# Tail combine of the GNN + MoE kernel: more row groups summed on the tensor engine, and a tighter combine schedule

A Trainium2 kernel in raw Bass, reviewed for correctness before it was run.

## The reference

~~~python
import numpy as np
import jax
import jax.numpy as jnp
def _softmax(x, axis=-1):
    return jax.nn.softmax(x, axis=axis)
def _gelu(x):
    return jax.nn.gelu(x, approximate=True)
def _silu(x):
    return jax.nn.silu(x)
def _sigmoid(x):
    return jax.nn.sigmoid(x)
def _layernorm(x, axis=-1, eps=1e-05):
    m = jnp.mean(x, axis=axis, keepdims=True)
    v = jnp.var(x, axis=axis, keepdims=True)
    return (x - m) / jnp.sqrt(v + eps)
def _scatter_add(tgt, idx, src, axis=0):
    return tgt.at[idx].add(src)
def _segment_sum(src, seg, n):
    return jax.ops.segment_sum(src, seg, n)
kernel_name = 'mk_adj_ffn_d1_adj_r2_ceec9e'
def setup_inputs(seed: int=0):
    np.random.seed(seed)
    _w = jnp.asarray
    def _rec_inputs():
        import jax
        import jax.numpy as jnp
        _gk = jax.random.key(seed)
        x = -0.0005207 + 1.001 * jax.random.normal(jax.random.fold_in(_gk, 1), (8192, 128), jnp.float32)
        _a = jax.random.bernoulli(jax.random.fold_in(_gk, 2), 0.00195312, (8192, 8192))
        _a = jnp.logical_or(_a, jnp.swapaxes(_a, -1, -2))
        _a = jnp.logical_or(_a, jnp.eye(8192, dtype=bool))
        _af = _a.astype(jnp.float32)
        _af = _af * jax.random.uniform(jax.random.fold_in(_gk, 3), (8192, 8192), jnp.float32, 0.05, 2.05)
        adj = _af
        return (x, adj)
    x, adj = _rec_inputs()
    def _L0_gnn_setup():
        import jax, jax.numpy as jnp
        import numpy as np
        N = 4096
        D = 128
        CUTOFF = 1.0
        MU = 1.0
        SIGMA = 0.5
        def sensitivity(r, mu, sigma):
            return jnp.exp(-(1.0 / r - 1.0 / mu) ** 2 / (2.0 * sigma * sigma))
        key = jax.random.key(seed)
        k_z, k_d, k_w = jax.random.split(key, 3)
        z = jax.random.normal(k_z, (N, D), dtype=jnp.float32)
        dist_matrix = jax.random.uniform(k_d, (N, N), dtype=jnp.float32) * 2.0 + 0.05
        W = jax.random.normal(k_w, (D, D), dtype=jnp.float32)
        B = jnp.zeros((D,), dtype=jnp.float32)
        return {'z': z, 'dist_matrix': dist_matrix, 'W': W, 'B': B}
    _L0_gnn_all = _L0_gnn_setup()
    _L0_gnn_in = {k: v for k, v in _L0_gnn_all.items() if k in ('W', 'B')}
    del _L0_gnn_all
    def _L0_ffn_setup():
        import jax, jax.numpy as jnp
        import numpy as np
        B, S, H, F, E, K = (8, 2048, 128, 256, 16, 2)
        EPS = 1e-05
        key = jax.random.key(seed)
        ks = jax.random.split(key, 9)
        sc = 0.02
        return {'x': jax.random.normal(ks[0], (B, S, H), dtype=jnp.float32), 'gate_w': jax.random.normal(ks[1], (H, E), dtype=jnp.float32) * sc, 'gate_b': jnp.zeros((E,), dtype=jnp.float32), 'w1': jax.random.normal(ks[2], (E, H, F), dtype=jnp.float32) * sc, 'b1': jnp.zeros((E, F), dtype=jnp.float32), 'w2': jax.random.normal(ks[3], (E, F, H), dtype=jnp.float32) * sc, 'b2': jnp.zeros((E, H), dtype=jnp.float32), 'gamma': jnp.ones((H,), dtype=jnp.float32), 'beta': jnp.zeros((H,), dtype=jnp.float32)}
    _L0_ffn_all = _L0_ffn_setup()
    _L0_ffn_in = {k: v for k, v in _L0_ffn_all.items() if k in ('gate_w', 'gate_b', 'w1', 'b1', 'w2', 'b2', 'gamma', 'beta')}
    del _L0_ffn_all
    return {'x': x, 'adj': adj, 'L0_gnn_W': _L0_gnn_in['W'], 'L0_gnn_B': _L0_gnn_in['B'], 'L0_ffn_gate_w': _L0_ffn_in['gate_w'], 'L0_ffn_gate_b': _L0_ffn_in['gate_b'], 'L0_ffn_w1': _L0_ffn_in['w1'], 'L0_ffn_b1': _L0_ffn_in['b1'], 'L0_ffn_w2': _L0_ffn_in['w2'], 'L0_ffn_b2': _L0_ffn_in['b2'], 'L0_ffn_gamma': _L0_ffn_in['gamma'], 'L0_ffn_beta': _L0_ffn_in['beta']}
def reference(x, adj, L0_gnn_W, L0_gnn_B, L0_ffn_gate_w, L0_ffn_gate_b, L0_ffn_w1, L0_ffn_b1, L0_ffn_w2, L0_ffn_b2, L0_ffn_gamma, L0_ffn_beta):
    import jax
    import jax.numpy as jnp
    def _L0_gnn_ref(z, dist_matrix, W, B):
        import jax, jax.numpy as jnp
        import numpy as np
        N = 4096
        D = 128
        CUTOFF = 1.0
        MU = 1.0
        SIGMA = 0.5
        def sensitivity(r, mu, sigma):
            return jnp.exp(-(1.0 / r - 1.0 / mu) ** 2 / (2.0 * sigma * sigma))
        msg = z @ W + B
        sens = sensitivity(dist_matrix, MU, SIGMA)
        weights = jnp.where(dist_matrix < CUTOFF, sens, 0.0)
        return weights @ msg
    def _L0_ffn_ref(x, gate_w, gate_b, w1, b1, w2, b2, gamma, beta):
        import jax, jax.numpy as jnp
        import numpy as np
        B, S, H, F, E, K = (8, 2048, 128, 256, 16, 2)
        EPS = 1e-05
        gate_logits = x @ gate_w + gate_b
        topk_vals, topk_idx = jax.lax.top_k(gate_logits, K)
        topk_w = jax.nn.softmax(topk_vals, axis=-1)
        h = jax.nn.relu(jnp.einsum('bsh,ehf->bsef', x, w1) + b1)
        expert_out = jnp.einsum('bsef,efh->bseh', h, w2) + b2
        sel = jnp.take_along_axis(expert_out, topk_idx[:, :, :, None], axis=2)
        moe = jnp.sum(topk_w[..., None] * sel, axis=2)
        y = x + moe
        mu = jnp.mean(y, axis=-1, keepdims=True)
        var = jnp.var(y, axis=-1, keepdims=True)
        return (y - mu) / jnp.sqrt(var + EPS) * gamma + beta
    x = x + _L0_gnn_ref(_layernorm(x, axis=-1), adj, L0_gnn_W, L0_gnn_B)
    x = x + _L0_ffn_ref(_layernorm(x, axis=-1)[None], L0_ffn_gate_w, L0_ffn_gate_b, L0_ffn_w1, L0_ffn_b1, L0_ffn_w2, L0_ffn_b2, L0_ffn_gamma, L0_ffn_beta)[0]
    return x
_drawn_inputs = setup_inputs
def setup_inputs(seed=0):
    import zlib
    import numpy as np
    out = dict(_drawn_inputs(seed))
    spreads = {'L0_gnn_B': (0.0, 0.335),
     'L0_ffn_gate_b': (0.0, 0.8),
     'L0_ffn_b1': (0.0, 2.0),
     'L0_ffn_b2': (0.0, 2.0),
     'L0_ffn_gamma': (1.0, 0.6),
     'L0_ffn_beta': (0.0, 0.8)}
    factors = {'L0_ffn_gate_w': 8.0, 'L0_ffn_w1': 8.0, 'L0_ffn_w2': 8.0}
    for name, (base, spread) in spreads.items():
        noise = np.random.default_rng([zlib.crc32(name.encode()), seed]).standard_normal(out[name].shape)
        drawn = base * np.exp(spread * noise) if base else spread * noise
        out[name] = jnp.asarray(drawn.astype(out[name].dtype))
    for name, factor in factors.items():
        out[name] = (out[name] * factor).astype(out[name].dtype)
    return out
~~~

## The kernel before

This version passed the check below.

Parts that the change does not touch are left out, as marked.

~~~python
import math
import concourse.bass as bass
from concourse import mybir
from contextlib import ExitStack
F32 = mybir.dt.float32
BF16 = mybir.dt.bfloat16
I32 = mybir.dt.int32
U32 = mybir.dt.uint32
ALU = mybir.AluOpType
ACT = mybir.ActivationFunctionType
AX = mybir.AxisListType
P = 128
EPS = 1e-5
TINY = 1e-18
PEAK = math.exp(-2.0)
def gnn_moe_kernel(nc, x, adj, gnn_w, gnn_b, gate_w, gate_b, w1, b1, w2, b2, gamma, beta, out):
    N, D = x.shape
    E, _, F = w1.shape
    FT = F // P
    K = 2
    TB = 4
    ROWS = TB * P
    GROUPS = N // ROWS
    JC = 512
    CHUNKS = N // JC
    RING = 8
    PAIRS = JC // (2 * P)
    PPG = CHUNKS * PAIRS
    STEPS = GROUPS * PPG
    WSLOTS = 3
    TSLOTS = 3
    X_PARTS = RING // 2
    BEHIND = 2
    PARTS_OF = GROUPS // X_PARTS
    SQUARE_LEAD, LOG_LEAD, MASK_LEAD, PAIR_LEAD = 2, 3, 4, 5
    assert PAIRS == 2 and CHUNKS % RING == 0 and RING % 2 == 0
    BATCHES = (10, 6)
    UR, UW = P, P
    WIDE = D + 1
    NOWHERE = K * N
    FIRST = [sum(BATCHES[:b]) for b in range(len(BATCHES) + 1)]
    assert FIRST[-1] == GROUPS
    REGION = [n * ROWS + UR for n in BATCHES]
    BASE = [sum(E * r + UR for r in REGION[:b]) for b in range(len(BATCHES) + 1)]
    UNITS = [K * n * ROWS // UR + E for n in BATCHES]
    UNIT0 = [sum(UNITS[:b]) for b in range(len(BATCHES) + 1)]
    NU = UNIT0[-1]
    MOST = max(UNITS)
    KB = K * TB
    B1, W2, B2 = 0, FT, FT + FT * D
    BLOB = B2 + D
# ... lines 52 to 54 left out
    rows_in = nc.dram_tensor("rows_in", [BASE[-1], WIDE], F32).ap()
    by_token = nc.dram_tensor("by_token", [K * N, D], F32).ap()
    by_token_v = by_token.rearrange("(g b p k) d -> p g b (k d)", b=TB, p=P, k=K)
    y_kept = nc.dram_tensor("y_kept", [GROUPS, P, TB * D], F32).ap()
    ctx = ExitStack()
    with ctx:
        def sb(name, shape, dt=F32):
            return ctx.enter_context(nc.sbuf_tensor(name, shape, dt))
        def sem(name):
            return ctx.enter_context(nc.semaphore(name))
# ... lines 65 to 74 left out
        beta_bc = sb("beta_bc", [P, D])
        ident = sb("ident", [P, P])
        ones = sb("ones", [P, P])
        before = sb("before", [P, P])
# ... lines 79 to 82 left out
        upto_e = sb("upto_e", [P, E, E])
        region0 = sb("region0", [P, len(BATCHES), E])
        unit_steps = sb("unit_steps", [P, max(BATCHES) * TB])
        unit_no = sb("unit_no", [1, MOST])
        y_wide = sb("y_wide", [P, K, TB, WIDE])
# ... lines 88 to 108 left out
        ed = sb("ed", [P, TB])
        share = sb("share", [P, N // P, K])
        hot = sb("hot", [P, K, TB, E])
        both = sb("both", [P, TB + 1, E], BF16)
# ... lines 113 to 119 left out
        nexts = sb("nexts", [P, E])
        ends = sb("ends", [1, len(BATCHES), E], I32)
        count = sb("count", [P, E])
        units_of = sb("units_of", [P, E])
# ... lines 124 to 126 left out
        work = sb("work", [P, MOST * E])
        e_tab = sb("e_tab", [1, NU], I32)
        r_tab = sb("r_tab", [1, NU], I32)
        EARLY_SLOTS, LATE_SLOTS, RIN, RT, HT, RO, BACK, ZS, FIN = 11, 8, 28, 4, 4, 12, 3, 4, 2
        SLOTS = EARLY_SLOTS + LATE_SLOTS
        T_BANKS, H_BANKS, O_BANKS = 2, 3, 2
        TURN_LEAD, HIDDEN_LEAD = 3, 2
        ring = chunk[:, :, :, :].rearrange("p r b j -> p (r b j)")
        spent = msg[:, :, :].rearrange("p n d -> p (n d)")
        def carve(start, n, width, of=None):
            of = ring if of is None else of
            return [of[:, start + i * width:start + (i + 1) * width] for i in range(n)]
        RO_AT = RIN * WIDE
        HALF = RING // 2 * TB * JC
        rin = carve(0, RIN, WIDE)
        rT = carve(0, RT, 2 * UR, spent)
        hT = carve(RT * 2 * UR, HT, 2 * F, spent)
        ro = carve(RO_AT, RO, D)
        LAST_FIRST = FIRST[-2]
        DIAGS_AT = RT * 2 * UR + HT * 2 * F
        IN_MSG = (N // P * D - DIAGS_AT) // P
        weights_flat = wT[:, :, :].rearrange("p w r -> p (w r)")
        diags = carve(DIAGS_AT, IN_MSG, P, spent) + carve(0, BATCHES[-1] * KB - IN_MSG, P, weights_flat)
        LATE_AT = HALF + BACK * KB * D + (ZS + FIN) * ROWS
        slots = carve(RO_AT + RO * D, EARLY_SLOTS, F) + carve(LATE_AT, LATE_SLOTS, F)
        assert RO_AT + RO * D + EARLY_SLOTS * F <= HALF and LATE_AT + LATE_SLOTS * F <= 2 * HALF
        back = [t.rearrange("p (b k d) -> p b k d", b=TB, k=K) for t in carve(HALF, BACK, KB * D)]
        zs = [t.rearrange("p (b d) -> p b d", b=TB) for t in carve(HALF + BACK * KB * D, ZS, ROWS)]
        fin = [t.rearrange("p (b d) -> p b d", b=TB) for t in carve(HALF + BACK * KB * D + ZS * ROWS, FIN, ROWS)]
        tp = [ctx.enter_context(nc.psum_tensor(f"tp{i}", [P, 2 * ROWS], F32)) for i in range(TSLOTS)]
        acc = ctx.enter_context(nc.psum_tensor("acc", [P, ROWS], F32))
        misc = ctx.enter_context(nc.psum_tensor("misc", [P, ROWS], F32))
        first, second, third = [tp[(STEPS - i) % TSLOTS] for i in (3, 2, 1)]
        t_bank = [first[:, i * ROWS:i * ROWS + 2 * UR] for i in range(T_BANKS)]
        h_bank = [second[:, 0:2 * F], second[:, ROWS:ROWS + 2 * F], third[:, 0:2 * F]]
        o_bank = [third[:, ROWS:ROWS + 2 * D], acc[:, 0:2 * D]]
        z_bank = [t.rearrange("p (b d) -> p b d", b=TB) for t in (misc[:, :], first[:, 0:ROWS])]
        loaded = [sem(f"chunk_loaded{i}") for i in range(RING)]
        gate_in = sem("gate_in")
        weights_in = sem("weights_in")
        x_in = sem("x_in")
# ... lines 168 to 217 left out
        back_free = sem("back_free")
        z_in = [sem(f"z_in{i}") for i in range(ZS)]
        fin_ready = sem("fin_ready")
        diag_ready = sem("diag_ready")
        z_full = sem("z_full")
        gamma_ok = sem("gamma_ok")
        stored = [sem(f"stored{i}") for i in range(FIN)]
        block = ctx.enter_context(nc.Block())
        AT_ONCE, AHEAD, SLOT_AHEAD = 16, 13, 16
        GATE_DMAS, EXPERT_DMAS = 4, 3 + FT
        POOL_CONSTS = 8 + len(BATCHES)
        GUESS_AT, SCATTER_AT = 7, 52
        CONSTS = POOL_CONSTS + 3
        MASKS16 = 2
        MISC = 4
        SETUP_MISC = 2
        def batch_of(u):
            return max(b for b in range(len(BATCHES)) if UNIT0[b] <= u)
        GATE_PACE = 2
        TABLE_AT, PADS_AT = 59, 66
        TAIL_TABLES = len(BATCHES) - 1
        TABLE_STEPS = 13
        def table_step(b, g, m):
            room = (GROUPS - FIRST[b + 1] - 1) * PPG
            stride = min(5, (room - 2) // TABLE_STEPS)
            at = (g - FIRST[b + 1] - 1) * PPG + m
            if at in (0, 1):
                return at
            return 1 + (at - 1) // stride if at > 0 and (at - 1) % stride == 0 else -1
        COMBINE_WAIT, COMBINE_PACE, COMBINE_LONG, BACK_AHEAD = 20, 6, 16, 6
        starts = []
        for b, n in enumerate(BATCHES):
            for _ in range(n):
                at = UNIT0[b + 1] + COMBINE_WAIT
                starts.append(max(at, starts[-1] + COMBINE_PACE) if starts else at)
        LAST = starts[-1] + COMBINE_LONG + 2
        DIAG_AT = [12 + j for j in range((BATCHES[-1] - 1) * KB)] + [64 + j for j in range(KB)]
        assert 12 + (BATCHES[-1] - 1) * KB <= 64 and 64 + KB < starts[LAST_FIRST]
        def all_sent(engine, count):
            for i in range(RO):
                engine.wait_ge(sent[i], (count - i + RO - 1) // RO * 16)
        def row(t):
            return t.rearrange("(a d) -> a d", a=1).partition_broadcast(P)
        def rows(t, g):
            return t[:, g * TB:(g + 1) * TB, :] if len(t.shape) == 3 else t[:, g * TB:(g + 1) * TB]
        @block.sync
        def _(sp):
            def load(g, c):
                sp.dma_start(chunk[:, c % RING, :, :],
                             adj_v[:, g, :, c * JC:(c + 1) * JC]).then_inc(loaded[c % RING], 16)
            sp.dma_start(wgs[:, :], gnn_w).then_inc(x_in, 16)
            sp.dma_start(bg_bc[:, :], row(gnn_b)).then_inc(x_in, 16)
            per = N // P // X_PARTS
            for c in range(RING):
                load(0, c)
                if c % 2 == 0:
# ... lines 274 to 294 left out
            def pad(b, e):
                if e == 0:
                    sp.wait_ge(ends_ready, b + 1)
                    sp.wait_ge(pads_ok, 3)
                    _, values = nc.values_load_multi_w_load_instructions(
                        ends[0:1, b, :], engines=[mybir.EngineType.SP], min_val=0, max_val=BASE[-1] - UR,
                        skip_runtime_bounds_check_because="a region's start plus the rows counted in it")
                    region_ends.update(zip(range(E), values))
                sp.dma_start(rows_in[bass.ds(region_ends[e], UR), :], pads[:, :]).then_inc(padded, 16)
            for g in range(GROUPS):
                for c in range(CHUNKS):
                    if g == GROUPS - 1 and c + RING >= CHUNKS:
                        break
                    sp.wait_ge(turned, (g * CHUNKS + c + 1) * PAIRS)
                    n = c + RING
                    load(g + n // CHUNKS, n % CHUNKS)
                    if g == 0 and c == CHUNKS // 2:
                        load_gate_weights()
                    if g == 1 and c % 2 == 0 and c // 2 < EXPERT_DMAS:
                        load_expert_part(c // 2)
                    if c == 6 and g:
                        store_y(g - 1)
                    for b in range(TAIL_TABLES):
                        if g == FIRST[b + 1] + 1 and c < E // 2:
                            pad(b, 2 * c)
                            pad(b, 2 * c + 1)
            def load_rows(u):
                b = batch_of(u)
                if u == UNIT0[b]:
                    sp.wait_ge(table_ready, b + 1)
                    sp.wait_ge(padded, (b + 1) * E * 16)
                    sp.wait_ge(scattered, FIRST[b + 1] * KB * 16)
                    sp.wait_ge(spare_zero, len(BATCHES) * 16)
                if u == UNIT0[b] or u % AT_ONCE == 0:
                    upper = min(u // AT_ONCE * AT_ONCE + AT_ONCE, UNIT0[b + 1])
                    _, values = nc.values_load_multi_w_load_instructions(
                        r_tab[0:1, u:upper], engines=[mybir.EngineType.SP], min_val=0, max_val=BASE[-1] - UR,
                        skip_runtime_bounds_check_because="the table is clamped to the batch's last rows")
                    unit_rows.update(zip(range(u, upper), values))
                if u >= RIN:
# ... lines 335 to 351 left out
            def load_back(g):
                b = max(b for b in range(len(BATCHES)) if FIRST[b] <= g)
                if g == FIRST[b]:
                    all_sent(sp, UNIT0[b + 1])
                if g >= BACK:
                    sp.wait_ge(back_free, g - BACK + 1)
                sp.dma_start(back[g % BACK].rearrange("p b k d -> p b (k d)"), by_token_v[:, g, :, :]).then_inc(back_in[g % BACK], 16)
            def load_z(g):
                if g == 0:
                    sp.wait_ge(y_stored, (GROUPS - 1) * 16)
                if g == GROUPS - 1:
                    sp.wait_ge(y_stored, GROUPS * 16)
                if g >= ZS:
                    sp.wait_ge(fin_ready, g - ZS + 1)
                sp.dma_start(zs[g % ZS].rearrange("p b d -> p (b d)"), y_kept[g, :, :]).then_inc(z_in[g % ZS], 16)
            def store_out(g):
                sp.wait_ge(fin_ready, g + 1)
# ... lines 369 to 395 left out
        def _(pool):
            pool.memset(ident[:, :], 0.0).then_inc(blank, 1)
            pool.memset(before[:, :], 1.0).then_inc(blank, 1)
            pool.memset(ones[:, :], 1.0).then_inc(const_ok, 1)
# ... lines 400 to 424 left out
            def guess(g):
                pool.wait_ge(const_ok, CONSTS)
                pool.wait_ge(mv_ready, GROUPS + g + 1)
                pool.tensor_scalar(spread[:, :], mv_now[:, 0, :, 1], EPS, None, ALU.add).then_inc(spread_ready, 1)
                pool.wait_ge(spread_ready, g + 1)
                pool.tensor_tensor(rs[:, 0, :], spread[:, :], minus_half[:, :], ALU.pow).then_inc(guessed, 1)
            def name_rows(g):
                pool.wait_ge(scattered, g * KB * 16)
                for k in range(K):
                    pool.iota(y_wide[:, k, :, D].bitcast(I32), pattern=[[K * P, TB]], base=g * K * ROWS + k,
                              channel_multiplier=K).then_inc(ids_ready, 1)
            def scatter(g):
# ... lines 437 to 442 left out
                for k in range(K):
                    for b in range(TB):
                        pool.indirect_dma_start(
                            rows_in, bass.IndirectOffsetOnAxis(row_now[:, k, b:b + 1].bitcast(U32), 0),
                            y_wide[:, k, b, :], None).then_inc(scattered, 16)
            def send(u):
                pool.wait_ge(ro_ready, u + 1)
                pool.indirect_dma_start(
                    by_token, bass.IndirectOffsetOnAxis(rin[u % RIN][:, D:WIDE].bitcast(U32), 0),
                    ro[u % RO], None,
                    bounds_check=K * N - 1, oob_is_err=False).then_inc(sent[u % RO], 16)
            for g in range(GROUPS - 1):
# ... lines 455 to 465 left out
        def _(act):
# ... lines 467 to 513 left out
            for g in range(GROUPS):
                for m in range(PPG):
                    c, k = divmod(m, PAIRS)
                    weigh(g, m)
                    if g == 0 and k == 1 and c + 2 < GROUPS:
                        keep_turned(c + 2)
                    n = c + LOG_LEAD
                    if g == 0 or (g == 1 and c == 0):
                        (log if k == 0 else invert)(g + n // CHUNKS, n % CHUNKS)
                    elif not (g == GROUPS - 1 and n >= CHUNKS):
                        if m % 4 == 2:
                            log_two(g + n // CHUNKS, n % CHUNKS)
                        if m % 4 == 3 or m % 4 == 0:
                            invert(g + n // CHUNKS, n % CHUNKS)
                    if g:
                        gate_slot(g - 1, m - BEHIND)
                    elif k == 0 and (c + 2) % PARTS_OF == 0 and c + 2 < GROUPS:
                        guess_part((c + 2) // PARTS_OF)
            def copy_rows(q):
# ... lines 533 to 537 left out
            def hidden_bias(u, t):
# ... lines 539 to 541 left out
                if u == UNIT0[b]:
                    act.wait_ge(table_ready, 2 * b + 2)
                if t == 0 and (u == UNIT0[b] or u % AT_ONCE == 0):
                    upper = min(u // AT_ONCE * AT_ONCE + AT_ONCE, UNIT0[b + 1])
                    _, values = nc.values_load_multi_w_load_instructions(
                        e_tab[0:1, u:upper], engines=[mybir.EngineType.Activation], min_val=0, max_val=E - 1,
                        skip_runtime_bounds_check_because="a count of experts, clamped to the last one")
                    hidden_biases.update(zip(range(u, upper), values))
                return blobs[:, bass.ds(hidden_biases[u], 1), B1 + t:B1 + t + 1].rearrange("p a f -> p (a f)")
            def relu_hidden(q):
                act.wait_ge(hid_full, q + 1)
                if q >= HT:
                    act.wait_ge(o_full, q - HT + 1)
                for h in range(2):
                    for t in range(FT):
                        part = slice(h * F + t * P, h * F + (t + 1) * P)
                        ins = act.activation(hT[q % HT][:, part], h_bank[q % H_BANKS][:, part], ACT.Relu,
                                             bias=hidden_bias(2 * q + h, t))
                ins.then_inc(hT_ready, 1)
            def combine_slot(g, m):
                i = g % 3
                if m == 6:
                    guess(2 * GROUPS + g, i, X_PARTS + g)
                if m == 12:
                    act.wait_ge(rs_ready, g + 1)
                    z = z_bank[g % 2] if g >= LAST_FIRST else zs[g % ZS]
                    for b in range(TB):
                        ins = act.activation(zs[g % ZS][:, b, :], z[:, b, :], ACT.Identity,
                                             bias=shift[:, i, b:b + 1], scale=rs[:, i, b:b + 1])
                    ins.then_inc(zn_ready, 1)
            for q in range(TURN_LEAD):
                copy_rows(q)
            for q in range(HIDDEN_LEAD):
                relu_hidden(q)
            for i in range(LAST):
                if i % 2 == 0 and i // 2 + TURN_LEAD < NU // 2:
                    copy_rows(i // 2 + TURN_LEAD)
                if i % 2 == 0 and i // 2 + HIDDEN_LEAD < NU // 2:
                    relu_hidden(i // 2 + HIDDEN_LEAD)
                if i % GATE_PACE == 0:
                    gate_slot(GROUPS - 1, i // GATE_PACE)
                for g in range(GROUPS):
                    combine_slot(g, i - starts[g])
        @block.vector
        def _(dve):
# ... lines 587 to 601 left out
            def square(g, c):
                dve.wait_ge(inverted, g * CHUNKS + c + 1)
                dve.scalar_tensor_tensor(out=slot(c), in0=slot(c), scalar=2.0, in1=slot(c),
                                         op0=ALU.subtract, op1=ALU.mult).then_inc(squared, 1)
            def row_stats(src):
                for b in range(TB):
                    ins = dve.bn_stats(stats[:, b, :], src[:, b, :])
# ... lines 609 to 636 left out
            dve.wait_ge(x_in, 2 * 16)
            dve.tensor_scalar(wgs[:, :], wgs[:, :], PEAK, None, ALU.mult).then_inc(scaled, 1)
            dve.tensor_scalar(bg_bc[:, :], bg_bc[:, :], PEAK, None, ALU.mult).then_inc(scaled, 1)
            dve.memset(stats[:, :, :], 0.0).then_inc(const_ok, 1)
            dve.memset(both[:, TB, :], 0.0).then_inc(const_ok, 1)
# ... lines 642 to 647 left out
            def norm_stats(j):
                dve.wait_ge(x_part[j // PARTS_OF], 16)
                if j:
                    dve.wait_ge(mv_ready, j)
                row_stats(rows(xs, j))
                part_moments(j)
            def keep_messages(j):
                dve.wait_ge(misc_full, j * SETUP_MISC + 2)
                dve.wait_ge(normed, j // PARTS_OF + 1)
                for b in range(TB):
                    ins = dve.scalar_tensor_tensor(out=rows(msg, j)[:, b, :], in0=misc[:, b * D:(b + 1) * D],
                                                   scalar=rows(rstd, j)[:, b:b + 1], in1=bg_bc[:, :],
                                                   op0=ALU.mult, op1=ALU.add)
                ins.then_inc(misc_read, 1)
            def message_slot(m):
                c, k = divmod(m, PAIRS)
                if k == 0 and c + 5 < GROUPS:
                    norm_stats(c + 5)
                if k == 1 and c + 2 < GROUPS:
                    if (c + 2) % PARTS_OF == 0:
                        refine_part((c + 2) // PARTS_OF)
# ... lines 669 to 684 left out
            def gate_slot(g, m):
                results = SETUP_MISC * GROUPS + g * MISC
                if m == 2:
                    dve.wait_ge(misc_full, results + 1)
                    dve.tensor_tensor(rows(xs, g), misc[:, :].rearrange("p (b d) -> p b d", b=TB),
                                      rows(xs, g), ALU.add).then_inc(misc_read, 1)
                if m == 3:
                    dve.wait_ge(misc_read, 1 + results + 1)
                    row_stats(rows(xs, g))
                    row_moments(0)
                if m == 8:
                    refine(X_PARTS + g, 0, rs[:, 0, :])
                    need()
                    dve.wait_ge(scattered, g * KB * 16)
                    dve.wait_ge(twin_in, g * 16)
                    dve.wait_ge(y_stored, g * 16)
# ... lines 701 to 760 left out
                if m == 26:
                    dve.wait_ge(exp_ready, g + 1)
                    done(dve.tensor_scalar(dv[:, :], ed[:, :], 1.0, None, ALU.add))
                if m == 27:
                    need()
                    done(dve.reciprocal(dv[:, :], dv[:, :]))
                if m == 28:
                    need()
                    dve.tensor_copy(rows(share, g)[:, :, 0], dv[:, :])
                    done(dve.tensor_tensor(rows(share, g)[:, :, 1], ed[:, :], dv[:, :], ALU.mult))
                if m == 29:
                    need()
            def table_slot(b, m):
                n, most = BATCHES[b], BATCHES[b] * ROWS // UR
                first = region0[:, b, :]
                if m == 0:
                    need()
                    dve.wait_ge(misc_read, 1 + SETUP_MISC * GROUPS + FIRST[b + 1] * MISC)
                    dve.tensor_copy(ends[:, b, :], nexts[0:1, :]).then_inc(ends_ready, 1)
                    done(dve.tensor_tensor(count[:, :], nexts[:, :], first, ALU.subtract))
                if m == 1:
                    need()
                    if b + 1 < len(BATCHES):
                        done(dve.tensor_copy(nexts[:, :], region0[:, b + 1, :]))
                    over = work[:, 0:E * most].rearrange("p (e k) -> p e k", e=E)
# ... lines 786 to 817 left out
                if m == 9:
                    need()
                    dve.tensor_scalar(e_tab[:, now], u_e, float(E - 1), None, ALU.min).then_inc(table_ready, 1)
                    done(dve.tensor_tensor(u_s, unit_no[:, 0:UNITS[b]], u_s, ALU.subtract))
                if m == 10:
# ... lines 823 to 827 left out
                if m == 12:
                    need()
                    dve.tensor_scalar(r_tab[:, now], u_s, float(BASE[b + 1] - UR), None, ALU.min).then_inc(table_ready, 1)
            for g in range(GROUPS):
                if g == 1:
# ... lines 833 to 837 left out
                    done(dve.tensor_copy(nexts[:, :], region0[:, 0, :]))
                    dve.tensor_scalar(gamma_bc[:, :], gamma_bc[:, :], -0.5, None, ALU.mult).then_inc(gamma_ok, 1)
                for m in range(PPG):
                    if g and m == BEHIND - 1:
                        gate_sum(g - 1)
                    c, k = divmod(m, PAIRS)
                    if g == 1 and m == 0:
                        mask(g, MASK_LEAD)
                    n = c + (SQUARE_LEAD if k else MASK_LEAD if g == 0 else PAIR_LEAD)
                    if not (g == GROUPS - 1 and n >= CHUNKS):
                        (mask if k == 0 else square)(g + n // CHUNKS, n % CHUNKS)
                    if g == 0:
                        message_slot(m)
                    else:
                        gate_slot(g - 1, m - BEHIND)
                    for b in range(TAIL_TABLES):
# ... lines 854 to 858 left out
                    dve.wait_ge(weights_in, EXPERT_DMAS * 16)
                if u == UNIT0[b]:
                    dve.wait_ge(table_ready, 2 * b + 2)
                if u == UNIT0[b] or u % AT_ONCE == 0:
                    upper = min(u // AT_ONCE * AT_ONCE + AT_ONCE, UNIT0[b + 1])
                    _, values = nc.values_load_multi_w_load_instructions(
                        e_tab[0:1, u:upper], engines=[mybir.EngineType.DVE], min_val=0, max_val=E - 1,
                        skip_runtime_bounds_check_because="a count of experts, clamped to the last one")
                    experts.update(zip(range(u, upper), values))
            def add_bias(u):
                dve.wait_ge(o_full, u // 2 + 1)
                if u >= RO:
                    dve.wait_ge(sent[u % RO], u // RO * 16)
                dve.tensor_tensor(ro[u % RO], o_bank[u // 2 % O_BANKS][:, u % 2 * D:(u % 2 + 1) * D],
                                  blobs[:, bass.ds(experts[u], 1), B2:B2 + D].rearrange("p a d -> p (a d)"),
                                  ALU.add).then_inc(ro_ready, 1)
            def combine_slot(g, m):
                i, z = g % 3, zs[g % ZS]
                if m == 0 and g < LAST_FIRST:
                    dve.wait_ge(z_in[g % ZS], (g // ZS + 1) * 16)
                    dve.wait_ge(back_in[g % BACK], (g // BACK + 1) * 16)
                if m in (0, 1) and g < LAST_FIRST:
                    if m == 1:
                        need()
                    for b in range(TB):
                        ins = dve.scalar_tensor_tensor(out=z[:, b, :], in0=back[g % BACK][:, b, m, :],
                                                       scalar=rows(share, g)[:, b, m:m + 1], in1=z[:, b, :],
                                                       op0=ALU.mult, op1=ALU.add)
                    done(ins)
                if m == 2:
                    need()
                    if g >= LAST_FIRST:
                        dve.wait_ge(z_full, g - LAST_FIRST + 1)
                    dve.sem_inc(back_free, 1)
                    row_stats(z_bank[g % 2] if g >= LAST_FIRST else z)
                if m == 3:
                    row_moments(i)
                if m == 8:
                    dve.wait_ge(guessed, X_PARTS + GROUPS + g + 1)
                    need()
                    link(dve.tensor_tensor(nt[:, :], rs[:, i, :], rs[:, i, :], ALU.mult))
                    link(dve.scalar_tensor_tensor(out=nt[:, :], in0=mv_now[:, i, :, 1], scalar=EPS, in1=nt[:, :],
                                                  op0=ALU.add, op1=ALU.mult))
                    done(dve.scalar_tensor_tensor(out=rs[:, i, :], in0=nt[:, :], scalar=3.0, in1=rs[:, i, :],
                                                  op0=ALU.subtract, op1=ALU.mult))
                if m == 9:
                    need()
                    dve.scalar_tensor_tensor(out=shift[:, i, :], in0=mv_now[:, i, :, 0], scalar=-1.0, in1=rs[:, i, :],
                                             op0=ALU.mult, op1=ALU.mult).then_inc(rs_ready, 1)
                if m == 14:
                    dve.wait_ge(zn_ready, g + 1)
                    if g == 0:
                        dve.wait_ge(gamma_ok, 1)
                    done(dve.tensor_tensor(z, z, gamma_bc[:, :].unsqueeze(1).to_broadcast([P, TB, D]), ALU.mult))
                if m == 15:
                    need()
                    if g >= FIN:
                        dve.wait_ge(stored[g % FIN], g // FIN * 16)
                    dve.tensor_tensor(fin[g % FIN], z, rows(xs, g), ALU.add).then_inc(fin_ready, 1)
            def make_diag(j):
                n, k = divmod(j, KB)
                if j == 0:
                    dve.wait_ge(added, WSLOTS + STEPS)
                dve.tensor_scalar(diags[j], ident[:, :], rows(share, LAST_FIRST + n)[:, k // K, k % K:k % K + 1], None,
                                  ALU.mult).then_inc(diag_ready, 1)
            dve.wait_ge(turned, (GROUPS - 1) * PPG + PPG - RING // 2 * PAIRS)
            fetch(0)
            gate_sum(GROUPS - 1)
            for i in range(LAST):
                if i % 2 == 0 and 2 <= i <= NU:
                    add_bias(i - 2)
                    add_bias(i - 1)
                if 1 <= i < NU:
                    fetch(i)
                if i % GATE_PACE == 0:
                    gate_slot(GROUPS - 1, i // GATE_PACE)
                table_slot(len(BATCHES) - 1, i - TABLE_AT)
                for j in range(BATCHES[-1] * KB):
                    if i == DIAG_AT[j]:
                        make_diag(j)
                for g in range(GROUPS):
                    combine_slot(g, i - starts[g])
        @block.tensor
        def _(pe):
            pe.sem_inc(added, WSLOTS)
            pe.wait_ge(const_ok, CONSTS)
            pe.wait_ge(scaled, 1)
            pe.matmul(misc[:, 0:D], ones[:, :], wgs[:, :], start=True, stop=True).then_inc(mean_full, 1)
            def turn_rows(src):
                for b in range(TB):
                    ins = pe.transpose(misc[:, b * P:(b + 1) * P], src[:, b, :], ident[:, :])
                ins.then_inc(misc_full, 1)
            def message_turn(j):
                pe.wait_ge(misc_read, 1 + j * SETUP_MISC)
                pe.wait_ge(x_part[j // PARTS_OF], 16)
                turn_rows(rows(xs, j))
            def message_products(j):
                pe.wait_ge(misc_read, 1 + j * SETUP_MISC + 1)
# ... lines 957 to 964 left out
            def gate_slot(g, m):
                results = 1 + SETUP_MISC * GROUPS + g * MISC
                if m == 1:
                    pe.wait_ge(accT_out, g + 1)
                    pe.wait_ge(misc_read, results)
                    for b in range(TB):
                        ins = pe.transpose(misc[:, b * P:(b + 1) * P], accT[:, b * P:(b + 1) * P], ident[:, :])
                    ins.then_inc(misc_full, 1)
                if m == 10:
# ... lines 974 to 989 left out
            def products(g, m):
                pe.wait_ge(weighted, WSLOTS + g * PPG + m + 1)
                if g and m == 0:
                    pe.wait_ge(accT_out, g)
                if g == 0 and m % PAIRS == 0:
                    pe.wait_ge(misc_read, 1 + (m // PAIRS + 1) * SETUP_MISC)
                for k in range(2):
# ... lines 997 to 1000 left out
            for g in range(GROUPS):
                if g == 1:
                    pe.wait_ge(gate_in, GATE_DMAS * 16)
                for m in range(PPG):
# ... lines 1005 to 1010 left out
                    for t in range(2):
                        for b in range(TB):
                            j = (2 * k + t) * P
                            ins = pe.transpose(tp[s % TSLOTS][:, t * ROWS + b * P:t * ROWS + (b + 1) * P],
                                               chunk[:, c % RING, b, j:j + P], ident[:, :])
                    ins.then_inc(turned, 1)
                    if s >= BEHIND:
                        products(*divmod(s - BEHIND, PPG))
                    if g == 0 and c + 2 < GROUPS:
                        (message_turn if k == 0 else message_products)(c + 2)
                    if g:
                        gate_slot(g - 1, m - BEHIND)
            def turn_rows_of(q):
                for h in range(2):
                    u = 2 * q + h
                    pe.wait_ge(rin_full[u % RIN], (u // RIN + 1) * 16)
                    if h == 0 and q >= T_BANKS:
                        pe.wait_ge(rT_ready, q - T_BANKS + 1)
                    ins = pe.transpose(t_bank[q % T_BANKS][:, h * UR:(h + 1) * UR], rin[u % RIN][:, 0:D], ident[:, :])
                ins.then_inc(rin_turned, 1)
            layers = {}
# ... lines 1032 to 1055 left out
            def output(q):
# ... lines 1057 to 1066 left out
                                        start=(t == 0), stop=(t == FT - 1))
                ins.then_inc(o_full, 1)
            assert BEHIND == 2 and T_BANKS == 2 and TURN_LEAD == 3 and HIDDEN_LEAD == 2
            turn_rows_of(0)
            turn_rows_of(1)
            products(GROUPS - 1, PPG - 2)
            turn_rows_of(2)
            hidden(0)
            products(GROUPS - 1, PPG - 1)
            hidden(1)
            for q in range(NU // 2):
                if q + TURN_LEAD < NU // 2:
                    turn_rows_of(q + TURN_LEAD)
                if q + HIDDEN_LEAD < NU // 2:
                    hidden(q + HIDDEN_LEAD)
                output(q)
                gate_slot(GROUPS - 1, q)
            def combine(g):
                z, n = z_bank[g % 2], g - LAST_FIRST
                pe.wait_ge(diag_ready, (n + 1) * KB)
                pe.wait_ge(z_in[g % ZS], (g // ZS + 1) * 16)
                pe.wait_ge(back_in[g % BACK], (g // BACK + 1) * 16)
                if n == 0:
                    pe.wait_ge(misc_read, 1 + SETUP_MISC * GROUPS + GROUPS * MISC)
                    pe.wait_ge(rT_ready, NU // 2)
                if n >= 2:
                    pe.wait_ge(zn_ready, g - 1)
                for b in range(TB):
                    for k in range(K):
                        pe.matmul(z[:, b, :], diags[n * KB + b * K + k], back[g % BACK][:, b, k, :], start=(k == 0), stop=False)
                    ins = pe.matmul(z[:, b, :], ident[:, :], zs[g % ZS][:, b, :], start=False, stop=True)
                ins.then_inc(z_full, 1)
            for g in range(LAST_FIRST, GROUPS):
                combine(g)
_INS = ['x', 'adj', 'L0_gnn_W', 'L0_gnn_B', 'L0_ffn_gate_w', 'L0_ffn_gate_b', 'L0_ffn_w1', 'L0_ffn_b1',
        'L0_ffn_w2', 'L0_ffn_b2', 'L0_ffn_gamma', 'L0_ffn_beta']
_OUTS = [((8192, 128), 'float32')]
def kernel(**inputs):
    import numpy as _np
    import concourse.bacc as _bacc
    from concourse import mybir as _mybir
    from concourse.bass_utils import run_bass_kernel_spmd as _run
    nc = _bacc.Bacc("TRN2", target_bir_lowering=False, num_devices=1)
    arrays, args = {}, []
    for name in _INS:
        a = _np.ascontiguousarray(inputs[name])
        arrays[f"in_{name}_dram"] = a
        args.append(nc.dram_tensor(f"in_{name}_dram", a.shape, _mybir.dt.from_np(a.dtype), kind="ExternalInput").ap())
    for i, (shape, dtype) in enumerate(_OUTS):
        dt = _mybir.dt.from_np(_np.dtype(dtype))
        args.append(nc.dram_tensor(f"out_{i}_dram", shape, dt, kind="ExternalOutput").ap())
# ... lines 1118 to 1122 left out
~~~

## The change

The change moves groups 8 and 9 from the vector engine's two-pass weighted sum to the tensor engine. The tensor engine multiplies the expert outputs by diagonal share matrices and adds the kept rows in PSUM, so eight of the sixteen groups now go that way. The sixteen extra diagonals take the rest of the spent weight slots and are built from step 8 of the tail. With less vector work per group, the combine starts come every 5 steps instead of 6, which shortens the tail.

~~~diff
--- before.py
+++ after.py
@@ -141,13 +141,13 @@
         rin = carve(0, RIN, WIDE)
         rT = carve(0, RT, 2 * UR, spent)
         hT = carve(RT * 2 * UR, HT, 2 * F, spent)
         ro = carve(RO_AT, RO, D)
-        LAST_FIRST = FIRST[-2]
+        PE_FROM = 8
         DIAGS_AT = RT * 2 * UR + HT * 2 * F
         IN_MSG = (N // P * D - DIAGS_AT) // P
         weights_flat = wT[:, :, :].rearrange("p w r -> p (w r)")
-        diags = carve(DIAGS_AT, IN_MSG, P, spent) + carve(0, BATCHES[-1] * KB - IN_MSG, P, weights_flat)
+        diags = carve(DIAGS_AT, IN_MSG, P, spent) + carve(0, (GROUPS - PE_FROM) * KB - IN_MSG, P, weights_flat)
         LATE_AT = HALF + BACK * KB * D + (ZS + FIN) * ROWS
         slots = carve(RO_AT + RO * D, EARLY_SLOTS, F) + carve(LATE_AT, LATE_SLOTS, F)
         assert RO_AT + RO * D + EARLY_SLOTS * F <= HALF and LATE_AT + LATE_SLOTS * F <= 2 * HALF
         back = [t.rearrange("p (b k d) -> p b k d", b=TB, k=K) for t in carve(HALF, BACK, KB * D)]
@@ -243,17 +243,17 @@
             at = (g - FIRST[b + 1] - 1) * PPG + m
             if at in (0, 1):
                 return at
             return 1 + (at - 1) // stride if at > 0 and (at - 1) % stride == 0 else -1
-        COMBINE_WAIT, COMBINE_PACE, COMBINE_LONG, BACK_AHEAD = 20, 6, 16, 6
+        COMBINE_WAIT, COMBINE_PACE, COMBINE_LONG, BACK_AHEAD = 20, 5, 16, 6
         starts = []
         for b, n in enumerate(BATCHES):
             for _ in range(n):
                 at = UNIT0[b + 1] + COMBINE_WAIT
                 starts.append(max(at, starts[-1] + COMBINE_PACE) if starts else at)
         LAST = starts[-1] + COMBINE_LONG + 2
-        DIAG_AT = [12 + j for j in range((BATCHES[-1] - 1) * KB)] + [64 + j for j in range(KB)]
-        assert 12 + (BATCHES[-1] - 1) * KB <= 64 and 64 + KB < starts[LAST_FIRST]
+        DIAG_AT = [8 + j for j in range((GROUPS - PE_FROM - 1) * KB)] + [64 + j for j in range(KB)]
+        assert 8 + (GROUPS - PE_FROM - 1) * KB <= 64 and 64 + KB < starts[PE_FROM]
         def all_sent(engine, count):
             for i in range(RO):
                 engine.wait_ge(sent[i], (count - i + RO - 1) // RO * 16)
         def row(t):
@@ -563,9 +563,9 @@
                 if m == 6:
                     guess(2 * GROUPS + g, i, X_PARTS + g)
                 if m == 12:
                     act.wait_ge(rs_ready, g + 1)
-                    z = z_bank[g % 2] if g >= LAST_FIRST else zs[g % ZS]
+                    z = z_bank[g % 2] if g >= PE_FROM else zs[g % ZS]
                     for b in range(TB):
                         ins = act.activation(zs[g % ZS][:, b, :], z[:, b, :], ACT.Identity,
                                              bias=shift[:, i, b:b + 1], scale=rs[:, i, b:b + 1])
                     ins.then_inc(zn_ready, 1)
@@ -873,12 +873,12 @@
                                   blobs[:, bass.ds(experts[u], 1), B2:B2 + D].rearrange("p a d -> p (a d)"),
                                   ALU.add).then_inc(ro_ready, 1)
             def combine_slot(g, m):
                 i, z = g % 3, zs[g % ZS]
-                if m == 0 and g < LAST_FIRST:
+                if m == 0 and g < PE_FROM:
                     dve.wait_ge(z_in[g % ZS], (g // ZS + 1) * 16)
                     dve.wait_ge(back_in[g % BACK], (g // BACK + 1) * 16)
-                if m in (0, 1) and g < LAST_FIRST:
+                if m in (0, 1) and g < PE_FROM:
                     if m == 1:
                         need()
                     for b in range(TB):
                         ins = dve.scalar_tensor_tensor(out=z[:, b, :], in0=back[g % BACK][:, b, m, :],
@@ -886,12 +886,12 @@
                                                        op0=ALU.mult, op1=ALU.add)
                     done(ins)
                 if m == 2:
                     need()
-                    if g >= LAST_FIRST:
-                        dve.wait_ge(z_full, g - LAST_FIRST + 1)
+                    if g >= PE_FROM:
+                        dve.wait_ge(z_full, g - PE_FROM + 1)
                     dve.sem_inc(back_free, 1)
-                    row_stats(z_bank[g % 2] if g >= LAST_FIRST else z)
+                    row_stats(z_bank[g % 2] if g >= PE_FROM else z)
                 if m == 3:
                     row_moments(i)
                 if m == 8:
                     dve.wait_ge(guessed, X_PARTS + GROUPS + g + 1)
@@ -918,9 +918,9 @@
             def make_diag(j):
                 n, k = divmod(j, KB)
                 if j == 0:
                     dve.wait_ge(added, WSLOTS + STEPS)
-                dve.tensor_scalar(diags[j], ident[:, :], rows(share, LAST_FIRST + n)[:, k // K, k % K:k % K + 1], None,
+                dve.tensor_scalar(diags[j], ident[:, :], rows(share, PE_FROM + n)[:, k // K, k % K:k % K + 1], None,
                                   ALU.mult).then_inc(diag_ready, 1)
             dve.wait_ge(turned, (GROUPS - 1) * PPG + PPG - RING // 2 * PAIRS)
             fetch(0)
             gate_sum(GROUPS - 1)
@@ -932,9 +932,9 @@
                     fetch(i)
                 if i % GATE_PACE == 0:
                     gate_slot(GROUPS - 1, i // GATE_PACE)
                 table_slot(len(BATCHES) - 1, i - TABLE_AT)
-                for j in range(BATCHES[-1] * KB):
+                for j in range((GROUPS - PE_FROM) * KB):
                     if i == DIAG_AT[j]:
                         make_diag(j)
                 for g in range(GROUPS):
                     combine_slot(g, i - starts[g])
@@ -1081,9 +1081,9 @@
                     hidden(q + HIDDEN_LEAD)
                 output(q)
                 gate_slot(GROUPS - 1, q)
             def combine(g):
-                z, n = z_bank[g % 2], g - LAST_FIRST
+                z, n = z_bank[g % 2], g - PE_FROM
                 pe.wait_ge(diag_ready, (n + 1) * KB)
                 pe.wait_ge(z_in[g % ZS], (g // ZS + 1) * 16)
                 pe.wait_ge(back_in[g % BACK], (g // BACK + 1) * 16)
                 if n == 0:
@@ -1095,9 +1095,9 @@
                     for k in range(K):
                         pe.matmul(z[:, b, :], diags[n * KB + b * K + k], back[g % BACK][:, b, k, :], start=(k == 0), stop=False)
                     ins = pe.matmul(z[:, b, :], ident[:, :], zs[g % ZS][:, b, :], start=False, stop=True)
                 ins.then_inc(z_full, 1)
-            for g in range(LAST_FIRST, GROUPS):
+            for g in range(PE_FROM, GROUPS):
                 combine(g)
 _INS = ['x', 'adj', 'L0_gnn_W', 'L0_gnn_B', 'L0_ffn_gate_w', 'L0_ffn_gate_b', 'L0_ffn_w1', 'L0_ffn_b1',
         'L0_ffn_w2', 'L0_ffn_b2', 'L0_ffn_gamma', 'L0_ffn_beta']
 _OUTS = [((8192, 128), 'float32')]
~~~

## The check

The check is the build for the chip, then a run in the instruction-level simulator with its race detector on. The run must end, and the outputs must be finite and agree with the reference within bounds. The ways it can end:

A. it passes
B. a data race: two accesses to the same memory (SBUF, PSUM or DRAM) that nothing orders, a PSUM bank conflict among them
C. a semaphore race: a wait that different increments can meet, or an increment or clear that is not ordered with a wait and can change what the wait sees
D. deadlock or hang: instructions wait on each other for ever, whether the build finds the cycle, the simulator stops, or the run times out
E. NaN or inf turns up in an output or on the way
F. wrong values: finite, but they differ from the reference by more than the check allows
G. a read of memory that was never written or still holds another tile's data, or an access out of bounds
H. the build refuses the kernel: no space, an operand or instruction that the hardware rules do not allow, or a check of the builder such as low-precision accumulation
I. the chip stops the program with an error

## The review, before the run

Numbers used: GROUPS=16, KB=8, UNIT0=[0,96,160], NU=160. `starts` becomes 116,121,…,161 for groups 0–9 and 180,185,…,205 for groups 10–15.

**Diagonal storage.** 64 diagonals are needed. IN_MSG = (8192−3072)/128 = 40, so 24 go into `weights_flat`, which takes 3072 columns. The declaration of `wT` is not shown. Three slots of 2·ROWS give exactly 3072, and a step's two products need that slot size. `make_diag(0)` waits `added >= WSLOTS + STEPS`, so every product has finished reading `msg` and `wT`. Safe.

**DIAG_AT.** It runs over 8..63, then 64..71. Both asserts hold (64<=64 and 72<156). At i=8 the vector engine has already passed add_bias(0), which needs output(0), issued after the last product. The wait on `added` adds no cycle. Group 15's share is written at i=56 and group 14's in the main loop. A later `need()` covers both before their diagonals. `diag_ready` reaches 64, and the last wait asks for 64.

**Deadlock.** DVE at i=158 waits `z_full` 1, and combine(8) follows output(79). That output needs biases through unit 155, added at i=156. It also needs relu_hidden(79), issued at ACT step 154, whose earlier waits reach DVE step 150 at most. combine(8) does not need add_bias(158). Loading back and z for group 8 needs combine steps of groups 5 and 4, at 143 and 151. `load_z` now waits on a step about level with its likely issue point. SP's row loads should be far enough ahead, but that schedule is partly hidden.

**PSUM.** z_bank[0] is `misc` and z_bank[1] shares a bank with t_bank[0]. combine(8) waits for the last `misc_read` and all of `rT_ready`. From n=2, `pe.wait_ge(zn_ready, g - 1)` protects reuse. Safe.

**Three-deep buffers.** `mv_now`, `rs` and `shift` return after 15 steps. Group g+3's moments come at starts[g]+18, after the `zn_ready` wait at m=14. `nt` is covered by `need()` at m=9. `zs`, `back` and `fin` keep their `fin_ready`, `back_free` and `stored` waits.

**`stats`, a single buffer.** `row_stats` writes it at m=2 and `row_moments` reads it at m=3. `row_stats` opens with no wait of its own. At pace 6, group g's m=8 fell in the same iteration as group g+1's m=2 and came first. Its `guessed` wait implied that group g's moments were complete. At pace 5 the next write comes at starts[g]+7, one step before that wait.

Other waits cover most pairs:
- For groups 1–7, m=0's `done` and m=1's `need()` come after the previous group's moments.
- For groups 8 and 9, group g−2's m=14 `done` (with g the previous group) and later `need()` do the same.
- For groups 12–15, combine(g) waits `zn_ready >= g-1`. That descends from a `rs_ready` increment issued after the previous group's moments.

Group 10 to 11 has none of these. Group 10's moments read `stats` at i=183 and group 11 writes it at i=187. Group 9's last `done` was at i=175. Groups 10 and 11 skip m=0/1. combine(11) waits only `zn_ready >= 10`, from group 9. The `need()` at i=187 covers only work up to the last `done`, while the moments most likely signal `mv_ready`, which nothing there awaits.

Program order is all that remains between that read and that write. `norm_stats` guards this same reuse with `dve.wait_ge(mv_ready, j)`, a wait of the engine on its own increment. That suggests the detector does not accept queue order here. The doubts are the hidden body of `row_moments` and the detector's treatment of a same-engine write after read.

**Numerics.** Groups 8 and 9 use the fp32 diagonal path already accepted for groups 10–15. Share indices match `diags[n * KB + b * K + k]`.

Least trusted: reuse of `stats` from group 10 to group 11.

A 0.33, B 0.54, C 0.02, D 0.05, E 0.005, F 0.015, G 0.02, H 0.015, I 0.005

Forecast: B

## The result

The version failed with a data race.

~~~text
RaceCondition: Single-core race (core 0)
WRITE(stats) without proper synchronization with prior op READ(stats) which is DVE instruction #1947, but this WRITE is only synchronized with DVE instructions through #1946.
Prior Instruction I-15600 : DVE BNStatsAggregate wait:S[vector_step]>=409 out=[dt.float32@mv_now_set+8:[[24, 128], [1, 2]]] in=[dt.float32@stats_set:[[24, 128], [1, 6]]] 
Current Instruction I-15607 : DVE BNStats out=[dt.float32@stats_set:[[24, 128], [1, 6]]] in=[dt.float32@tp2_set:[[1024, 128], [1, 128]]] 
~~~

## The repair

A later version passed the same check. Against the failing version:

~~~diff
--- before.py
+++ after.py
@@ -883,18 +883,19 @@
                     for b in range(TB):
                         ins = dve.scalar_tensor_tensor(out=z[:, b, :], in0=back[g % BACK][:, b, m, :],
                                                        scalar=rows(share, g)[:, b, m:m + 1], in1=z[:, b, :],
                                                        op0=ALU.mult, op1=ALU.add)
                     done(ins)
                 if m == 2:
                     need()
                     if g >= PE_FROM:
                         dve.wait_ge(z_full, g - PE_FROM + 1)
+                        dve.wait_ge(mv_ready, 2 * GROUPS + g)
                     dve.sem_inc(back_free, 1)
                     row_stats(z_bank[g % 2] if g >= PE_FROM else z)
                 if m == 3:
                     row_moments(i)
                 if m == 8:
                     dve.wait_ge(guessed, X_PARTS + GROUPS + g + 1)
                     need()
                     link(dve.tensor_tensor(nt[:, :], rs[:, i, :], rs[:, i, :], ALU.mult))
                     link(dve.scalar_tensor_tensor(out=nt[:, :], in0=mv_now[:, i, :, 1], scalar=EPS, in1=nt[:, :],
~~~

## Why

The fault is a missing order on the one `stats` buffer. `row_stats` writes it at m=2 of each combine slot, and `row_moments` reads it at m=3. It has one copy for all groups, unlike `mv_now`, `rs` and `shift`, which take the index `i = g % 3`.

**Which pair the tool names.** The read is a BNStatsAggregate into `mv_now_set+8`. A row of `mv_now` holds 24 elements, eight per value of `i`. The input is `stats` at offset zero, so this is b=0 and the offset 8 means i=1.

The write takes its input from `tp2_set` at offset zero. STEPS is 512, so `first` is `tp[509 % 3]`, which is tp2, and `z_bank[1]` is its first ROWS columns. The writer is therefore an odd group of 8 or more.

An odd group whose predecessor has i=1 is only group 11, after group 10. Groups 8, 12 and 14 give i = 2, 0 and 2.

**Why nothing orders them.** `COMBINE_PACE` went from 6 to 5. Group 10 starts at 180 and group 11 at 185.

- i=182: group 10 writes `stats`. i=183: group 10 reads it.
- i=187: group 11 writes `stats`.
- i=188: group 10 reaches m=8, with `dve.wait_ge(guessed, X_PARTS + GROUPS + g + 1)`.

At pace 6 group 11 started at 186. Its m=2 and group 10's m=8 both fell at i=188. `for g in range(GROUPS)` runs group 10 first, so the `guessed` wait came before the write. That wait most likely rests on group 10's moments, through `mv_ready`; the body of the scalar engine's `guess` is left out. At pace 5 the write goes one step ahead of it.

No other wait fills the gap. Groups 10 and 11 skip m=0 and m=1. The wait `pe.wait_ge(zn_ready, g - 1)` for group 11 asks for 10, which is group 9, whose `rs_ready` increment is issued at i=170, before group 10's moments. The `need()` before the write reaches only the last operation marked for it.

The message fits. The reader waited `S[vector_step]>=409`, and the write is synchronized through #1946, one instruction before the reader #1947. Most likely #1946 is the last bn_stats of group 10. The bodies of `row_moments` and `need` are left out, so that step is inferred.

**The repair.** One line is added at m=2 for groups from PE_FROM on: `dve.wait_ge(mv_ready, 2 * GROUPS + g)`. Sixteen counts come from the setup and sixteen from the gate. The value therefore covers the combine moments through group g−1. For group 11 it is 43, which group 10's moments supply.

The line makes the write wait for the real completion of the reads, so it cures the fault. The awaited work is already issued earlier on the same queue, so the line cannot form a cycle. Groups below 8 do not need it: the `done` of m=0 follows the previous moments, and `need()` at m=1 waits for it.

The rest of the first change, PE_FROM and the diagonals and their schedule, is not the cause. Groups 10 and 11 were already on the tensor engine before it. Those lines and pace 5 remain in the version that passed.

**Not settled.** The message names one race, so it does not show whether another pair would also have been reported. Pace 6 with PE_FROM = 8 was not run.

## On a chip

Nothing shown settles it. The Trainium skill's page "VectorE: DVE Perf Modes" reports stale data for a read after a write on the same engine with no semaphore, but measures no write after a read. Here the read is the earlier instruction in an in-order queue, so harm looks unlikely, but that is inference. The wait for `z_full` adds no order here, since group 11's sum does not depend on group 10's moments.

## The review in hindsight

The forecast was right, and so was the pair. The deciding step was to write out `starts` with real numbers and compare group g's m=8 with group g+1's m=2: "At pace 5 the next write comes at starts[g]+7, one step before that wait."

The review then went through most neighbouring pairs and looked for another wait that would cover each. That left "Group 10 to 11 has none of these." The tool's offsets, i=1 for the reader and tp2 for the writer, name this pair.

It also found in `norm_stats` the guard `dve.wait_ge(mv_ready, j)` for the same reuse. This is the semaphore on which the repair waits. The doubt it kept, the hidden body of `row_moments` and how the detector treats a write after a read on one engine, was a fair one. No real flaw shows.

## What to carry to other kernels

When the pace of a software-pipelined schedule changes, list each buffer with a single copy. Then recompute at which step it is next written and which wait stands before that write. A wait meant for something else may have been the only order, and moving the write one step ahead of it removes the order. In this run the race detector did not accept queue order on the vector engine for a write after a read, so look before each such write for a wait that implies the reader's completion.
